# A change to a kernel

A Trainium2 kernel in raw Bass. Each change is traced through the code before it is run; then its result is given, and at the end why.

## The inputs

From the reference program:

~~~python
kernel_name = 'mk_xattn_ffn_d4_seqx_r8_3784f4'
~~~

The reference program's inputs, by name, type and shape:

~~~text
x: float32 [8, 256, 128]
ctx_1024: float32 [8, 512, 128]
fside_BxS2_0: float32 [8, 512]
mask_Bx1xSxS2_ik0: int32 [8, 1, 256, 512]
mask_BxS2_bf1: bool [8, 512]
L0_ffn_router_w: float32 [16, 128]
L0_ffn_router_b: float32 [16]
L0_ffn_w1: float32 [512, 128]
L0_ffn_b1: float32 [512]
L0_ffn_w2: float32 [128, 512]
L0_ffn_b2: float32 [128]
L1_xattn_Wv: float32 [128, 128]
L1_xattn_Wk: float32 [128, 128]
L1_xattn_Wq: float32 [128, 128]
L1_xattn_Wo: float32 [128, 128]
L1_xattn_bo: float32 [128]
L1_ffn_norm1_w: float32 [128]
L1_ffn_w1: float32 [512, 128]
L1_ffn_act_scale: float32 [1]
L1_ffn_act_bias: float32 [1]
L1_ffn_norm2_w: float32 [512]
L1_ffn_w2: float32 [128, 512]
L2_xattn_Wq: float32 [1024, 128]
L2_xattn_Wkv: float32 [2048, 128]
L2_xattn_Wout: float32 [128, 1024]
L2_xattn_b_out: float32 [128]
L2_ffn_wqkv: float32 [2, 128, 1536]
L2_ffn_q_scale: float32 [2, 64]
L2_ffn_k_scale: float32 [2, 64]
L2_ffn_wo: float32 [2, 512, 128]
L2_ffn_ln_g: float32 [2, 128]
L2_ffn_ln_b: float32 [2, 128]
L2_ffn_w1: float32 [2, 128, 682]
L2_ffn_b1: float32 [2, 682]
L2_ffn_w2: float32 [2, 341, 128]
L2_ffn_b2: float32 [2, 128]
L3_xattn_wq: float32 [128, 128]
L3_xattn_bq: float32 [128]
L3_xattn_wk: float32 [128, 128]
L3_xattn_bk: float32 [128]
L3_xattn_wv: float32 [128, 128]
L3_xattn_bv: float32 [128]
L3_xattn_wo: float32 [128, 128]
L3_xattn_bo: float32 [128]
L3_ffn_clip_x: float32 [1]
L3_ffn_clip_down: float32 [1]
L3_ffn_w_gate: float32 [352, 128]
L3_ffn_w_up: float32 [352, 128]
L3_ffn_w_down: float32 [128, 352]
~~~

## The kernel

This version passes the check below. Parts that the changes do not touch are left out, as marked.

~~~python
import numpy as np
import concourse.bass as bass
from concourse import mybir
from contextlib import ExitStack
F32 = mybir.dt.float32
BF16 = mybir.dt.bfloat16
I32 = mybir.dt.int32
U8 = mybir.dt.uint8
ACT = mybir.ActivationFunctionType
ALU = mybir.AluOpType
AX = mybir.AxisListType
P = 128
B = 8
D = 128
S = 256
KV = 512
TPB = S // P
CPB = KV // P
NT = B * TPB
PAIRS = B // 2
AHEAD = 2
HEADS = 16
# ... lines 23 to 26 left out
        self.sem = ctx.enter_context(nc.semaphore(name))
        self.before = 0
    def after(self, n):
        return self.sem, n + self.before
# ... lines 31 to 74 left out
        self.normed = sig("normed")
# ... lines 76 to 116 left out
        self.zeroed = sig("zeroed")
# ... lines 118 to 120 left out
        self.st_filled = sig("st_filled")
# ... lines 122 to 124 left out
        self.ones_ready = sig("ones_ready")
        self.ones_moved = sig("ones_moved")
# ... lines 127 to 188 left out
class Norm:
# ... lines 190 to 202 left out
        m, half = self.m, self.tiles // 2
# ... lines 204 to 212 left out
    def scale(self, dve, b, u, src):
        m = self.m
        for w, js in enumerate(self.halves):
            dve.wait_ge(*m.row_rstd.after(2 * b + w + 1))
            for j in js:
                dve.tensor_scalar(self.xn[u][:, j, :], src(j), self.mv[:, j, 0:1], self.rs[:, j:j + 1],
                                  ALU.subtract, ALU.mult).then_inc(m.normed.sem, 1)
    def pool(self, pool, b):
        m, half = self.m, self.tiles // 2
# ... lines 222 to 229 left out
def l0_cross_attention(m):
    nc, d, x, k = m.nc, m.dram, m.x, m.consts
    with ExitStack() as ctx:
        sb = lambda name, shape, dt=F32: sbuf(m, ctx, f"{name}_l0x", shape, dt)
        norm = Norm(m, ctx, NT, "l0x", buffers=1)
        ctxT = sb("ctxT", [P, (B + 1) * KV])
        rows = sb("rows", [P, (B + 1) * CPB, D])
# ... lines 237 to 240 left out
        pT = [sb(f"pT{j}", [P, CPB, P]) for j in range(TPB)]
# ... lines 242 to 244 left out
        s_ps = [psum(m, ctx, f"s_ps{j}_l0x", [P, KV]) for j in range(TPB)]
        t_ps = [psum(m, ctx, f"t_ps{j}_l0x", [P, KV]) for j in range(TPB)]
        y_ps = [psum(m, ctx, f"y_ps{u}_l0x", [P, TPB * D]) for u in range(2)]
        with nc.Block() as block:
# ... lines 249 to 259 left out
            def _(pool):
                pool.memset(xnT[:, B * S:], 0.0).then_inc(m.zeroed.sem, 1)
                norm.pool(pool, 0)
            @block.vector
            def _(dve):
                norm.vector(dve, 0, 0, lambda j: x[:, j, :])
                def find_max(b, u, j):
                    dve.wait_ge(*m.scores_ready.after(TPB * b + j + 1))
                    dve.tensor_reduce(nmax[:, u, j:j + 1], s_ps[j][:], AX.X, ALU.max, negate=True).then_inc(m.max_ready.sem, 1)
                for j in range(TPB):
                    find_max(0, 0, j)
                with dve.Fori(0, PAIRS) as i:
                    for u in range(2):
                        b = 2 * i + u
                        for j in range(TPB):
                            dve.wait_ge(*m.turned.after(TPB * b + j + 1))
                            dve.tensor_copy(pT[j][:].rearrange("p c t -> p (c t)"), t_ps[j][:]).then_inc(m.turned_copied.sem, 1)
# ... lines 277 to 288 left out
            def _(act):
# ... lines 290 to 294 left out
                act.wait_ge(*m.zeroed.after(1))
# ... lines 296 to 343 left out
def turn_all(m, pe, act, ring, first, src, dst, at0=0):
    for f in range(NT // 4):
        at = first(at0 + f)
        if pe is not None:
            pe.wait_ge(*m.normed.after(4 * f + 4))
# ... lines 349 to 355 left out
def l0_block_ffn(m):
# ... lines 357 to 361 left out
    with ExitStack() as ctx:
        sb = lambda name, shape, dt=F32: sbuf(m, ctx, f"{name}_l0f", shape, dt)
# ... lines 364 to 383 left out
        with nc.Block() as block:
# ... lines 385 to 395 left out
            def _(pool):
                pool.memset(chosenT[:], 0.0).then_inc(m.zeroed.sem, 1)
# ... lines 398 to 434 left out
            def _(act):
# ... lines 436 to 442 left out
                act.wait_ge(*m.zeroed.after(1))
# ... lines 444 to 503 left out
def head_attention(m, tag, hd, wq, wk, wv, wo, bo, bq=None, bk=None, bv=None, mask=None, key_mask=None, key_bias=None):
    nc, d, x, k = m.nc, m.dram, m.x, m.consts
    small = hd == D // HEADS
    G = 4 if small else 2
    NG = HEADS // G
# ... lines 509 to 516 left out
    masked = key_bias is None
    TURNS = B * S // 512
    DEEP, RING = (4, 2) if small else (2, 4)
# ... lines 520 to 526 left out
    after = {LAST: 2, SUMS: 3, OUT: 13} if small else {LAST: 1, SUMS: 2, OUT: 9}
# ... lines 528 to 535 left out
    assert max(after[f] for f in range(Q, V)) < UNITS - DEEP and max(after[f] for f in range(GROUP)) < UNITS - 1
    with ExitStack() as ctx:
        norm = Norm(m, ctx, NT, tag, buffers=1)
        sb = lambda name, shape, dt=F32: sbuf(m, ctx, f"{name}_{tag}", shape, dt)
# ... lines 540 to 555 left out
        pT = [sb(f"pT{n}", [P, G, CPB, S]) for n in range(2)]
        o = [sb(f"o{u}", [P, NG, S]) for u in range(2)]
        padded, first_zeros, later_zeros, zeros = [], [], [], [o[1][:], xnT[:, B * S:], nothing[:], invT[:]]
        if small:
            PAIR = HEADS // 2
            kT = [sb(f"kT{u}", [P, PAIR, KV], BF16) for u in range(2)]
# ... lines 562 to 564 left out
            parts = sb("parts", [P, 3, KV + S], BF16)
# ... lines 566 to 570 left out
            STACK = [(0, 0, 0), (8, 0, 1), (16, 1, 0), (24, 1, 1), (48, 0, 2), (56, 2, 0)]
# ... lines 572 to 598 left out
        s_ps = [psum(m, ctx, f"s_ps{n}_{tag}", [P, KV]) for n in range(DEEP)]
        t_ps = [psum(m, ctx, f"t_ps{n}_{tag}", [P, KV]) for n in range(2)]
        if not small:
            folds = s_ps + t_ps
            QUART = HEADS // 4
# ... lines 604 to 614 left out
        def unit_pT(n):
            h, j = divmod(n, TPB)
            return pT[h // G % 2][:, h % G, :, j * P:(j + 1) * P]
        cols512 = lambda f: slice(512 * f, 512 * f + 512)
        with nc.Block() as block:
            @block.sync
            def _(sp):
# ... lines 622 to 645 left out
                if small:
                    sp.wait_ge(*m.zeroed.after(NPADDED))
# ... lines 648 to 657 left out
                def stack(i, u):
                    b = 2 * i + u + 1
                    sp.wait_ge(*m.parts_split.after(2 * b + 1))
                    for w in range(2):
                        for row, _, of_k in STACK:
                            sp.dma_start(kT[1 - u][64 * w + row:64 * w + row + hd, :, :], parts[64 * w:64 * w + 64, of_k, 0:KV])\
                                .then_inc(m.stacked[1 - u].sem, 16)
                    if isinstance(i, int):
                        sp.wait_ge(*m.zeroed.after(NFIRST))
                    sp.wait_ge(*m.parts_split.after(2 * b + 2))
                    for w in range(2):
                        for row, of_q, _ in STACK:
                            sp.dma_start(q[1 - u][64 * w + row:64 * w + row + hd, w:HEADS:2, :],
                                         parts[64 * w:64 * w + 64, of_q, KV:KV + S]).then_inc(m.stacked[1 - u].sem, 16)
                if small:
                    sp.wait_ge(*m.zeroed.after(NK0))
                    stack(-1, 1)
                    sp.wait_ge(*m.zeroed.after(NFIRST + NLATER))
# ... lines 676 to 694 left out
            def _(pool):
                for t in padded + first_zeros[:1]:
                    pool.memset(t, 0.0).then_inc(m.zeroed.sem, 1)
                norm.pool(pool, 0)
                def split(i, u, side):
                    b = 2 * i + u + 1
                    src, cols = ((k_all[:], slice(0, KV)), (q_all[:, bass.ds(b * S, S)], slice(KV, KV + S)))[side]
                    at = 6 * b + 3 * side
                    nothing = zero[:, 0:cols.stop - cols.start]
                    pool.tensor_tensor(parts[:, 0, cols], src, nothing, ALU.add).then_inc(m.pool_step.sem, 1)
                    pool.wait_ge(*m.pool_step.after(at + 1))
                    pool.sem_inc(m.passed.sem, 1)
                    pool.tensor_tensor(rest[:, cols], src, parts[:, 0, cols], ALU.subtract).then_inc(m.pool_step.sem, 1)
                    pool.wait_ge(*m.pool_step.after(at + 2))
                    pool.tensor_tensor(parts[:, 1, cols], rest[:, cols], nothing, ALU.add).then_inc(m.pool_step.sem, 1)
                    pool.wait_ge(*m.pool_step.after(at + 3))
                    pool.tensor_tensor(parts[:, 2, cols], rest[:, cols], parts[:, 1, cols], ALU.subtract)\
                        .then_inc(m.parts_split.sem, 1)
                def split_inv(b):
                    part = lambda r: inv_parts[:, :, r, :]
                    heads = lambda t: t[:].rearrange("p (t h) -> p t h", h=HEADS)
# ... lines 716 to 723 left out
                if small:
                    pool.memset(first_zeros[1], 0.0).then_inc(m.zeroed.sem, 1)
                    pool.wait_ge(*m.zeroed.after(NK0))
                    pool.wait_ge(*ring.empty(*prepared(K)))
                    split(-1, 1, 0)
                    pool.memset(first_zeros[2], 0.0).then_inc(m.zeroed.sem, 1)
                    pool.wait_ge(*m.zeroed.after(NFIRST))
# ... lines 731 to 733 left out
                for t in later_zeros:
                    pool.memset(t, 0.0).then_inc(m.zeroed.sem, 1)
                pool.wait_ge(*m.zeroed.after(NFIRST + NLATER))
# ... lines 737 to 748 left out
            def _(dve):
# ... lines 750 to 766 left out
                if small:
                    for t in (v[0], v[1], pT[1]):
# ... lines 769 to 798 left out
                def convert_mask(i, u):
# ... lines 800 to 803 left out
                    else:
                        of = key_u8[:, bass.ds(b * KV, KV)].unsqueeze(1)
# ... lines 806 to 810 left out
                def maximum(i, u, n):
                    dve.wait_ge(*m.scores_ready.after(UNITS * (2 * i + u) + n + 1))
                    if n == 0:
                        dve.wait_ge(*(m.mask_ready.after(2 * i + u + 1) if masked else m.bias_moved[u].after(16 * (i + 1))))
                    dve.sem_inc(m.passed.sem, 1)
                    dve.tensor_tensor_reduce(out=minus_s[n % (2 * DEEP)][:], in0=s_ps[n % DEEP][:], in1=added(u, n), scale=-1.0, scalar=3e38,
                                             op0=ALU.add, op1=ALU.min, accum_out=nmax[:, u, n:n + 1]).then_inc(m.max_ready.sem, 1)
                if masked:
# ... lines 819 to 823 left out
                def attend(i, u, last=False):
                    b = 2 * i + u
                    for n in range(DEEP, UNITS + DEEP):
# ... lines 827 to 838 left out
                        if c == UNITS // 2 and masked:
# ... lines 840 to 849 left out
            def _(act):
                def drain(i, u, f, at, unused=False):
# ... lines 852 to 859 left out
                    if f == SUMS:
                        act.wait_ge(*ring.full(*at))
                        act.activation(invT[0:3 * HEADS, :], ring.bank(*at[1:])[0:3 * HEADS, 0:S], ACT.Copy).then_inc(ring.drains(*at[1:]), 1)
# ... lines 863 to 899 left out
                def exponential(i, u, n):
                    h, j = divmod(n, TPB)
                    act.wait_ge(*m.max_ready.after(UNITS * (2 * i + u) + n + 1))
                    act.activation(probs[n % (2 * DEEP)][:], minus_s[n % (2 * DEEP)][:], ACT.Exp, bias=nmax[:, u, n:n + 1], scale=-1.0,
# ... lines 904 to 927 left out
            def _(pe):
                def fold_bias():
                    pe.wait_ge(*m.loaded.after(16 * NLOAD))
                    pe.matmul(t_ps[0][0:1, 0:D], k["ones"][0:1, 0:1], bo_s[:], start=True, stop=False)
# ... lines 932 to 934 left out
                def group_outputs(i, u, f, at, halves=range(2)):
# ... lines 936 to 942 left out
                    for half in halves:
                        for c in range(half * CPB // 2, (half + 1) * CPB // 2):
                            for hh in range(G):
                                ins = pe.matmul(bank[W * hh:W * (hh + 1), 0:S], v[of][:, c, (G * g + hh) * W:(G * g + hh + 1) * W],
                                                pT[g % 2][:, hh, c, :], start=(c == 0), stop=(c == CPB - 1))
                    if 1 in halves:
                        ins.then_inc(ring.fills(*at[1:]), 1)
                def fill(i, u, f, at, unused=False):
# ... lines 951 to 956 left out
                    if f == SUMS:
                        pe.wait_ge(*m.inv_split.after(b + 1))
                        pe.wait_ge(*ring.free(*at))
                        for j in range(TPB):
                            ins = pe.matmul(bank[0:3 * HEADS, j * P:(j + 1) * P], inv_parts[:, j].rearrange("p r h -> p (r h)"), k["ident_bf"],
# ... lines 962 to 970 left out
                    elif f == OUT:
                        pe.wait_ge(*ring.free(*at))
                        pe.wait_ge(*ring.empty(at[0], at[1], at[2] + (order.index(OUT - 1) - order.index(OUT) if i is not PAIRS else -1)))
                        for j in range(TPB):
                            out = bank[:, j * D:(j + 1) * D]
                            pe.matmul(out, k["ones"][0:1, :], bo_s[:], start=True, stop=False)
# ... lines 977 to 998 left out
                def scores(i, u, n):
                    h, j = divmod(n, TPB)
                    out = s_ps[n % DEEP][:]
                    if small and n == 0:
                        pe.wait_ge(*m.stacked[u].after(16 * NSTACK * (i + 1)))
                    pe.matmul(out, q[u][:, h, j * P:(j + 1) * P], kT[u][:, h // 2, :] if small else ctxT[u][:], start=True, stop=True)\
# ... lines 1005 to 1008 left out
                else:
                    for n in range(4):
                        for h in range(QUART):
                            own, pair = slice(hd * (n % 2), hd * (n % 2 + 1)), n // 2 * QUART + h
                            ins = pe.matmul(folds[n][:, h * D:(h + 1) * D], wq_s[own, pair, :], wk_s[own, pair, :], start=True, stop=True)
                        ins.then_inc(m.weights_folded.sem, 1)
                for f in range(TURNS):
                    at = first(T0 + f)
                    pe.wait_ge(*m.normed.after(4 * f + 4))
# ... lines 1018 to 1040 left out
                pe.wait_ge(*m.zeroed.after(NFIRST + NLATER))
# ... lines 1042 to 1074 left out
        for s, n in ((m.loaded, 16 * NLOAD), (m.step, NSTEP), (m.ready_made, 1), (m.qk_loaded, 16 * NQK),
                     (m.zeroed, NFIRST + NLATER), (m.streamed[0], per_load * (PAIRS + 1)),
                     (m.streamed[1], per_load * (PAIRS + 1)), (m.mask_ready, B + 1 if masked else 0),
                     (m.bias_moved[0], 0 if masked else 16 * (PAIRS + 1)), (m.bias_moved[1], 0 if masked else 16 * (PAIRS + 1)),
# ... lines 1079 to 1085 left out
def pair_attention(m, tag, wq, wk, wv, wo, bo, bq=None, bk=None, bv=None, mask=None, mask_t=None, key_bias=None):
    nc, d, x, k = m.nc, m.dram, m.x, m.consts
    HD, PP = D // HEADS, HEADS // 2
    T = B * PP
    LEAD = 7
    NST, NV = 3, 2
# ... lines 1092 to 1101 stand in the diff
    for b in range(B):
        if b == 0:
            jobs += [(-100, 0, K, 0, 0), (-100, 1, XT, 0, 0), (-100, 2, Q, 0, 0)]
        elif b == 1:
            jobs += [(-LEAD, 0, XT, 1, 0), (-LEAD, 2, Q, 1, 0), (1 - LEAD, 0, K, 1, 0)]
# ... lines 1107 to 1116 left out
    with ExitStack() as ctx:
        sb = lambda name, shape, dt=F32: sbuf(m, ctx, f"{name}_{tag}", shape, dt)
# ... lines 1119 to 1121 left out
        xnT = [sb(f"xnT{u}", [P, S]) for u in range(2)]
        wq_s, wk_s, wv_s, wo_s, bo_s = sb("wq", [P, P]), sb("wk", [P, P]), sb("wv", [P, P]), sb("wo", [P, D]), sb("bo", [1, D])
        ctxT = [sb(f"ctxT{u}", [P, KV]) for u in range(3)]
# ... lines 1125 to 1131 stand in the diff
        nmax = [sb(f"nmax{u}", [P, TPB, 2, 4]) for u in range(2)]
        mrest = sb("mrest", [P, TPB, 2, 4])
        mparts = sb("mparts", [P, TPB, 2, 3, 4], BF16)
        mT = [sb(f"mT{u}", [24, S], BF16) for u in range(2)]
        pT = [sb(f"pT{u}", [P, 2, CPB, S]) for u in range(4)]
        o = [sb(f"o{u}", [P, 4, S]) for u in range(2)]
        inv = sb("inv", [P, TPB, HEADS])
# ... lines 1139 to 1141 left out
        if masked:
# ... lines 1143 to 1145 left out
            maskT_b = [sb(f"maskT_b{u}", [P, CPB, S], BF16) for u in range(2)]
        if biased:
            kb, kb_rest, kb_parts = sb("kb", [B, KV]), sb("kb_rest", [B, KV]), sb("kb_parts", [B, 3, KV], BF16)
            kb_rows = sb("kb_rows", [3 * B, KV], BF16)
        st_ps = [psum(m, ctx, f"st_ps{n}_{tag}", [P, 2, 512]) for n in range(2)]
        s_ps = [psum(m, ctx, f"s_ps{n}_{tag}", [P, KV]) for n in range(2)]
        pv_ps = psum(m, ctx, f"pv_ps_{tag}", [P, 512])
        misc = psum(m, ctx, f"misc_{tag}", [P, 512])
        NQK = 32 + (32 if bq is not None else 0) + (16 if biased else 0)
        NLOAD = 48 + (16 if bq is not None else 0)
        unit = lambda t, i: 4 * (t + LEAD) + i
# ... lines 1157 to 1166 left out
        def split_k(eng, step, at):
            split(eng, step, at, k_all[:], lambda r: parts[:, r, 0:KV], rest[:, 0:KV], zero[:], m.k_split)
        def split_q(eng, step, at):
            split(eng, step, at, q_all[:], lambda r: parts[:, r, KV:], rest[:, KV:], zero[:, 0:S], m.q_split)
        with nc.Block() as block:
            @block.sync
            def _(sp):
# ... lines 1174 to 1181 left out
                def stack_k(b):
                    sp.wait_ge(*m.k_split.after(b + 1))
                    if b >= NST:
                        sp.wait_ge(*m.st_filled.after(4 * PP * (b - NST + 1)))
                    for w in range(2):
                        for row, _, of_k in STACK:
                            sp.dma_start(kT[b % NST][64 * w + row:64 * w + row + HD, :, :], parts[64 * w:64 * w + 64, of_k, 0:KV])\
                                .then_inc(m.stack_landed[b % NST].sem, 16)
                    for w in range(2 if biased else 0):
                        if b == 0:
                            sp.wait_ge(*m.bias_moved[0].after(16))
                        sp.dma_start(kT[b % NST][64 * w + 48:64 * w + 51, :, :],
                                     kb_rows[3 * b:3 * b + 3, :].unsqueeze(1).to_broadcast([3, PP, KV]))\
                            .then_inc(m.stack_landed[b % NST].sem, 16)
                sp.dma_start(wk_s[:], wk).then_inc(m.qk_loaded.sem, 16)
                load_ctx(0)
                sp.dma_start(wq_s[:], wq).then_inc(m.qk_loaded.sem, 16)
                if bq is not None:
                    for dst, src in ((bk_s, bk), (bq_s, bq)):
                        sp.dma_start(dst[:], src.rearrange("o (p n) -> (o p) n", n=1)).then_inc(m.qk_loaded.sem, 16)
                if biased:
                    sp.dma_start(kb[:], key_bias).then_inc(m.qk_loaded.sem, 16)
                if masked:
# ... lines 1205 to 1216 stand in the diff
                stack_k(0)
                load_ctx(1)
                if masked:
# ... lines 1220 to 1224 left out
                    sp.dma_start(bv_s[:], bv.rearrange("o (p n) -> (o p) n", n=1)).then_inc(m.loaded.sem, 16)
                load_ctx(2)
                if masked:
# ... lines 1228 to 1242 stand in the diff
                        if 3 <= b:
                            sp.wait_ge(*m.misc_filled.after(number[V, b - 3, 0] + 1))
                            load_ctx(b)
# ... lines 1246 to 1248 left out
                    if b < B:
                        stack_q(b)
                        if masked and b >= 2:
                            sp.wait_ge(*m.mask_ready.after(b - 1))
                            load_mask(b)
                    if b <= B:
                        move_max(b - 1, 0)
                        if masked and 2 <= b < B:
# ... lines 1257 to 1259 left out
            def _(pool):
# ... lines 1261 to 1263 left out
                def convert_mask(b):
                    pool.wait_ge(*landed(m.mask_landed, b, 16))
                    if b >= 2:
                        for n in range(2):
                            pool.wait_ge(*m.s_drained[n].after(2 * PP * (b - 1)))
                    pool.tensor_scalar(mask_b[b % 2][:], mask_i[b % 2][:], 0.0, MASKED, ALU.is_equal, ALU.mult).then_inc(m.mask_ready.sem, 1)
                def convert_mask_t(b):
                    pool.wait_ge(*landed(m.mask_t_landed, b, 16))
                    if b >= 2:
                        pool.wait_ge(*m.st_filled.after(4 * PP * (b - 1)))
                    pool.tensor_scalar(maskT_b[b % 2][:], maskT_i[b % 2][:], 0.0, MASKED, ALU.is_equal, ALU.mult)\
                        .then_inc(m.mask_t_ready.sem, 1)
                def split_keys(b):
                    pool.wait_ge(*m.misc_drained.after(number[K, b, 0] + 1))
                    pool.wait_ge(*landed(m.stack_landed, b - 1, STACKED))
                    split_k(pool, m.pool_step, 6 * (b - 1) + 3 * (b == 1))
                def split_queries(b):
                    pool.wait_ge(*m.misc_drained.after(number[Q, b, 0] + 1))
                    pool.wait_ge(*landed(m.stack_landed, b - 1, STACKED))
                    split_q(pool, m.pool_step, 6 * (b - 1) + 3 * (b != 1))
                def split_max(b, half):
# ... lines 1285 to 1287 left out
                    if n >= 1:
                        pool.wait_ge(*m.misc_filled.after(number[MX, (n - 1) // 2, (n - 1) % 2] + 1))
                    part = lambda r: mparts[:, :, :, r, :]
# ... lines 1291 to 1303 stand in the diff
                for b in range(B):
                    if b >= 2:
                        order.append((8 * b - 20.9, power, (b,)))
                    if b >= 1:
                        order.append((8 * b - 17.5 if b > 1 else -5.5, split_keys, (b,)))
                        order.append((8 * b - 14.8 if b > 1 else -6.5, split_queries, (b,)))
                        if masked:
                            order.append((8 * b - 14.7 if b > 1 else -5.4, convert_mask, (b,)))
                    if masked:
# ... lines 1313 to 1317 left out
            def _(dve):
# ... lines 1319 to 1326 left out
                def scale(b):
# ... lines 1328 to 1330 left out
                    for j in range(TPB):
                        dve.tensor_scalar(xn[b % 2][:, j, :], x[:, TPB * b + j, :], mv[:, b, j, 0:1], rs[:, b, j:j + 1],
                                          ALU.subtract, ALU.mult).then_inc(m.normed.sem, 1)
                def maximum(t, i):
                    b, p = divmod(t, PP)
# ... lines 1336 to 1340 left out
                    if masked and i == 0 and p == 0:
# ... lines 1342 to 1344 left out
                    if masked:
                        dve.tensor_tensor_reduce(out=junk[n % 2][:], in0=s_ps[n % 2][:], in1=mask_b[b % 2][:, j, :], scale=-1.0, scalar=3e38,
                                                 op0=ALU.add, op1=ALU.min, accum_out=to).then_inc(m.s_drained[n % 2].sem, 1)
                    else:
                        dve.tensor_reduce(to, s_ps[n % 2][:], AX.X, ALU.max, negate=True).then_inc(m.s_drained[n % 2].sem, 1)
                def normalise(b, j):
                    heads = misc[:].rearrange("p (h w) -> p h w", w=32)
                    dve.wait_ge(*m.misc_filled.after(number[OT, b, j] + 1))
                    dve.reciprocal(inv[:, j, :], heads[:, :, HD]).then_inc(m.sums_inverted.sem, 1)
                    dve.wait_ge(*m.sums_inverted.after(TPB * b + j + 1))
                    dve.tensor_tensor(on[:, j, :].rearrange("p (h e) -> p h e", e=HD), heads[:, :, 0:HD],
                                      inv[:, j, :].unsqueeze(2).to_broadcast([P, HEADS, HD]), ALU.mult).then_inc(m.misc_drained.sem, 1)
                def add_output(b):
                    dve.wait_ge(*m.misc_filled.after(number[OUT, b, 0] + 1))
# ... lines 1359 to 1364 stand in the diff
                scale(0)
                dve.wait_ge(*m.zeroed.after(1))
                dve.wait_ge(*m.qk_loaded.after(NQK))
                if bq is not None:
                    dve.tensor_scalar(bq_s[:], bq_s[:], SC, None, ALU.mult).then_inc(m.ready_made.sem, 1)
                if biased:
# ... lines 1371 to 1380 left out
                for t in range(-LEAD, LAST_SLOT + 1):
                    for i in range(4):
                        if t + LEAD < T:
                            maximum(t + LEAD, i)
# ... lines 1385 to 1395 left out
            @block.scalar
            def _(act):
                def exponential(t, s):
# ... lines 1399 to 1405 stand in the diff
                    act.wait_ge(*m.pv_done.after(group + 1))
                    act.activation(o[b % 2][:, g, :], pv_ps[:, 0:S], ACT.Copy).then_inc(m.pv_copied.sem, 1)
                def drain(job, b, half):
# ... lines 1409 to 1425 left out
                        else:
                            act.activation(k_all[:], misc[:], ACT.Identity, bias=bk_s[:, 0:1]).then_inc(m.misc_drained.sem, 1)
                    if job == V:
# ... lines 1429 to 1435 stand in the diff
                        n = 2 * b + half
                        if n >= 2:
                            act.wait_ge(*landed(m.max_moved, n - 2, 32))
                        act.activation(mT[n % 2][:], misc[0:24, 0:S], ACT.Copy).then_inc(m.misc_drained.sem, 1)
# ... lines 1440 to 1442 left out
                    act.wait_ge(*m.qk_loaded.after(NQK))
                drain(K, 0, 0)
# ... lines 1445 to 1453 stand in the diff
                        if i == 0 and 0 <= t - 1 < T:
                            exponential(t - 1, 1)
# ... lines 1456 to 1463 left out
            def _(pe):
                def fill(job, b, half):
# ... lines 1466 to 1468 left out
                    if job == XT:
                        pe.wait_ge(*m.normed.after(TPB * (b + 1)))
# ... lines 1471 to 1486 left out
                    if job == MX:
                        pe.wait_ge(*m.max_split.after(2 * b + half + 1))
                        for j in range(TPB):
                            ins = pe.matmul(misc[0:24, j * P:(j + 1) * P], mparts[:, j].rearrange("p w r n -> p (w r n)"), k["ident_bf"],
# ... lines 1491 to 1498 left out
                    if job == OUT:
                        if bv is not None and b == 0:
                            pe.wait_ge(*m.turned_copied.after(1))
                        for j in range(TPB):
                            out = misc[:, j * D:(j + 1) * D]
# ... lines 1504 to 1526 stand in the diff
                    n = 4 * t + i
                    if p == 0 and i == 0:
# ... lines 1529 to 1536 stand in the diff
                    pe.wait_ge(*m.exp_done.after(2 * (2 * group + 1) + c // 2 + 1))
                    if c == 0:
# ... lines 1539 to 1542 left out
                    for hh in range(4):
                        ins = pe.matmul(pv_ps[32 * hh:32 * hh + 32, 0:S], v[b % NV][:, c, (4 * g + hh) * 32:(4 * g + hh + 1) * 32],
                                        pT[(2 * group + hh // 2) % 4][:, hh % 2, c, :], start=(c == 0), stop=(c == CPB - 1))
# ... lines 1546 to 1550 left out
                if bv is not None:
                    pe.wait_ge(*m.loaded.after(NLOAD))
                    pe.matmul(pv_ps[0:1, 0:D], k["ones"][0:1, 0:1], bo_s[:], start=True, stop=False)
                    pe.matmul(pv_ps[0:1, 0:D], bv_s[:], wo_s[:], start=False, stop=True).then_inc(m.turned.sem, 1)
                    pe.wait_ge(*m.turned_copied.after(1))
                for t in range(-LEAD, LAST_SLOT + 1):
                    for i in range(4):
# ... lines 1558 to 1566 stand in the diff
                            outputs((t - 2) // 2, 2 * (t % 2) + i // 2)
# ... lines 1568 to 1574 stand in the diff
                     (m.s_filled[0], 2 * T), (m.s_filled[1], 2 * T), (m.s_drained[0], 2 * T), (m.s_drained[1], 2 * T),
                     (m.st_filled, 4 * T), (m.exp_done, 2 * T), (m.pv_done, T // 2), (m.pv_copied, T // 2),
                     (m.misc_filled, len(jobs)), (m.misc_drained, len(jobs)), (m.sums_inverted, NT), (m.ready_made, int(bq is not None)),
# ... lines 1578 to 1581 left out
        for n, s in enumerate(m.stack_landed):
            s.before += STACKED * len(range(n, B, NST))
        if masked:
# ... lines 1585 to 1598 left out
def l1_bit_ffn(m):
# ... lines 1600 to 1605 left out
    with ExitStack() as ctx:
        sb = lambda name, shape, dt=F32: sbuf(m, ctx, f"{name}_l1f", shape, dt)
# ... lines 1608 to 1634 left out
        with nc.Block() as block:
# ... lines 1636 to 1656 left out
            def _(dve):
# ... lines 1658 to 1673 left out
                def quantise(s, n, at, tiles, rows, src, weight, r, dst, summed, width):
                    dve.tensor_tensor(r[:, rows, :], src[:, rows, :], weight[:].unsqueeze(1).to_broadcast([P, tiles, width]), ALU.mult)\
# ... lines 1676 to 1694 left out
                def round_rows(s, at, tiles, tile, r, dst, rows):
                    for j in range(tiles):
                        row = r[:, tile(j), :]
                        dve.tensor_scalar(row, row, qs[s][:, tile(j)], MAGIC, ALU.mult, ALU.add).then_inc(m.step.sem, 1)
                    dve.wait_ge(*m.step.after(at + tiles))
                    dve.tensor_scalar(dst[:, rows, :], r[:, rows, :], MAGIC, QMAX, ALU.subtract, ALU.min).then_inc(m.x_quantised.sem, 1)
                dve.wait_ge(*m.normed.after(NT))
                quantise(0, 1, SETUP, NT, slice(0, NT), xn, n1w, xr, xq, NT, D)
                round_rows(0, SETUP + 6, NT, lambda j: slice(j, j + 1), xr, xq, slice(0, NT))
                def quantise_hidden(i):
                    at = SETUP + 6 + NT + ROW_STEPS * i
                    rows = slice(0, TS) if isinstance(i, int) and i == 0 else bass.ds(TS * i, TS)
# ... lines 1707 to 1719 left out
            def _(act):
                for j in range(NT):
                    act.wait_ge(*m.normed.after(j + 1))
# ... lines 1723 to 1754 left out
            def _(pe):
                pe.wait_ge(*m.ready_made.after(1))
                pe.matmul(w_ps[:], k["ones"], wsum[:], start=True, stop=True).then_inc(m.max_spread.sem, 1)
                pe.wait_ge(*m.x_quantised.after(1))
                for u in range(2):
                    for j in range(NT // 2):
                        ins = pe.transpose(t_ps[u][:].bitcast(BF16)[:, j * P:(j + 1) * P], xq[:, u * NT // 2 + j, :], k["ident_bf"])
# ... lines 1762 to 1770 left out
                def output(i):
                    pe.wait_ge(*m.x_quantised.after(i + 2))
                    for u in range(2):
                        pe.wait_ge(*m.turned_copied.after(2 * i + u + 1))
                        for j in range(2):
                            for c in range(HC):
                                ins = pe.transpose(t_ps[u][:].bitcast(BF16)[:, (j * HC + c) * P:(j * HC + c + 1) * P],
                                                   hq[:, bass.ds(TS * i + 2 * u + j, 1), c * P:(c + 1) * P].rearrange("p t n -> p (t n)"),
                                                   k["ident_bf"])
# ... lines 1780 to 1800 left out
    half, tiles = D // 2, NT // 2
# ... lines 1802 to 1814 left out
def local_attention(m, layer):
    nc, d, x, k = m.nc, m.dram, m.x, m.consts
    NH, HD = 8, 64
    INNER = NH * HD
    NG = NH // 2
    BAND = 3 * P
    TILES = (slice(0, P), slice(P, BAND))
    DEEP, RING = 2, 4
# ... lines 1823 to 1831 left out
    after = {QK: 1, QK + 1: 1, QK + 2: 2, QK + 3: 2, LAST: 1, SUMS: 2, TURN: 1, TURN + 1: 3, TURN + 2: 3, TURN + 3: 4, SPREAD: 5,
             SPREAD + 1: 5, V: 4, V + 1: 6, OUT: 6}
# ... lines 1834 to 1840 left out
    with ExitStack() as ctx:
        sb = lambda name, shape, dt=F32: sbuf(m, ctx, f"{name}_l2a{layer}", shape, dt)
        wqkv = sb("wqkv", [P, 3 * INNER])
        wo = sb("wo", [P, NG, D])
        scales = sb("scales", [P, 2, HD])
        ta, tb = sb("ta", [P, 2, TPB, HD]), sb("tb", [P, 2, TPB, HD])
# ... lines 1847 to 1849 left out
        qk = sb("qk", [P, TPB, 2, NH, HD])
# ... lines 1851 to 1853 left out
        own, other = sb("own", [P, TPB, 2, NH, HD]), sb("other", [P, TPB, 2, NH, HD])
        q = [sb(f"q{u}", [P, NH, S]) for u in range(2)]
        kT = [sb(f"kT{u}", [P, NG, S]) for u in range(2)]
# ... lines 1857 to 1860 left out
        inv_parts = sb("inv_parts", [P, TPB, 3, HEADS], BF16)
# ... lines 1862 to 1864 left out
        pT = [sb(f"pT{n}", [P, 2, 3, P]) for n in range(2)]
# ... lines 1866 to 1868 left out
        s_ps = [psum(m, ctx, f"s_ps{n}_l2a{layer}", [P, 512]) for n in range(DEEP)]
# ... lines 1870 to 1877 left out
        def other_half(eng, j, w):
            for hf in range(2):
                to, of = slice(32 * hf, 32 * hf + 32), slice(32 - 32 * hf, 64 - 32 * hf)
                eng.tensor_tensor(other[:, j, w, :, to], qk[:, j, w, :, of], tb[:, w, j, to].unsqueeze(1).to_broadcast([P, NH, 32]),
                                  ALU.mult).then_inc(m.rotated.sem, 1)
        with nc.Block() as block:
# ... lines 1884 to 1892 left out
            def _(pool):
                zeros = [hT[:, B * S:], o[1][:], nothing[:], inv_parts[:], invT[:]] + [t[:] for t in q]
                for t in zeros:
                    pool.memset(t, 0.0).then_inc(m.zeroed.sem, 1)
                pool.memset(sums[:, 1], 1.0).then_inc(m.zeroed.sem, 1)
                pool.wait_ge(*m.ready_made.after(6))
                pool.sem_inc(m.passed.sem, 1)
                pool.wait_ge(*m.zeroed.after(8))
# ... lines 1901 to 1912 left out
                def rotate(b, at):
# ... lines 1914 to 1920 left out
                    for j in range(TPB):
                        cols = slice(j * 2 * NH, (j + 1) * 2 * NH)
# ... lines 1923 to 1937 left out
            def _(dve):
                shift_tokens(m, None, dve, None, ring, first, hb)
                dve.wait_ge(*m.loaded.after(64))
                for w, (a, bb) in enumerate((("rot_qa", "rot_qb"), ("rot_ka", "rot_kb"))):
                    sc = lambda lo, n: scales[:, w, lo:lo + n].unsqueeze(1).to_broadcast([P, TPB, n])
                    fa = k[a].rearrange("p (t e) -> p t e", e=HD)
                    fb = k[bb].rearrange("p (t e) -> p t e", e=HD)
                    dve.tensor_tensor(ta[:, w], fa, sc(0, HD), ALU.mult).then_inc(m.ready_made.sem, 1)
# ... lines 1946 to 1949 left out
                dve.memset(pT[(NG - 1) % 2][:], 0.0).then_inc(m.ready_made.sem, 1)
                dve.wait_ge(*m.zeroed.after(8))
                dve.sem_inc(m.passed.sem, 1)
                def sum_squares(b, j):
                    dve.wait_ge(*m.h_squared.after(TPB * b + j + 1))
                    dve.tensor_reduce(ss[:, j, :], sq[:, j].rearrange("p (h e) -> p h e", e=HD), AX.X, ALU.add)\
# ... lines 1956 to 1958 left out
                def own_part(b, j, at):
# ... lines 1960 to 1964 left out
                    dve.tensor_tensor(own[:, j], qk[:, j], ta[:, :, j, :].unsqueeze(2).to_broadcast([P, 2, NH, HD]), ALU.mult)\
                        .then_inc(m.step.sem, 1)
                def normalise(b, j):
# ... lines 1968 to 1978 left out
                    dve.tensor_tensor(heads, heads, rn[:, j * 2 * NH:(j + 1) * 2 * NH].unsqueeze(2).to_broadcast([P, 2 * NH, HD]),
                                      ALU.mult).then_inc(m.normed.sem, 1)
# ... lines 1981 to 2006 left out
                def maxima(i, u, n):
                    dve.wait_ge(*m.scores_ready.after(NH * (2 * i + u) + n + 1))
                    dve.sem_inc(m.passed.sem, 1)
                    for j, cols in enumerate(TILES):
                        dve.tensor_tensor_reduce(out=minus_s[n % (2 * DEEP)][:, cols], in0=s_ps[n % DEEP][:, cols], in1=k["band"][:, cols],
# ... lines 2012 to 2015 left out
                def attend(i, u, left=2):
                    b = 2 * i + u
                    at = lambda f: turn(i, u, f)
                    for n in range(DEEP, NH + DEEP):
# ... lines 2020 to 2025 left out
                        dve.tensor_copy(pT[c // 2 % 2][:, c % 2].rearrange("p c t -> p (c t)"), t_ps[c % 2][:, 0:BAND])\
# ... lines 2027 to 2046 left out
            def _(act):
# ... lines 2048 to 2052 left out
                def drain(i, u, f, at, unused=False):
# ... lines 2054 to 2062 left out
                    if TURN <= f < V and (f - TURN) % 2 == 0:
                        cols = slice((f - TURN) // 2 * P, ((f - TURN) // 2 + 1) * P)
# ... lines 2065 to 2067 left out
                        act.activation(q[1 - u][HD:P, 1:NH:2, cols], bank[HD:P], ACT.Copy).then_inc(ring.drains(*at[1:]), 1)
# ... lines 2069 to 2076 left out
                    if f == SUMS:
                        act.wait_ge(*ring.full(*at))
                        act.activation(invT[0:3 * HEADS, :], ring.bank(*at[1:])[0:3 * HEADS, 0:S], ACT.Copy).then_inc(ring.drains(*at[1:]), 1)
# ... lines 2080 to 2087 left out
                act.wait_ge(*m.zeroed.after(8))
# ... lines 2089 to 2126 left out
            def _(pe):
# ... lines 2128 to 2140 left out
                pe.wait_ge(*m.zeroed.after(8))
                def fill(i, u, f, at, prepares=None, unused=False):
# ... lines 2143 to 2155 left out
                    elif f < V:
                        j, w = divmod(f - TURN, 2)
                        pe.wait_ge(*m.normed.after(TPB * (b + 1) + j + 1))
# ... lines 2159 to 2245 left out
def gelu_ffn(m, layer):
# ... lines 2247 to 2252 left out
    with ExitStack() as ctx:
        sb = lambda name, shape, dt=F32: sbuf(m, ctx, f"{name}_l2f{layer}", shape, dt)
# ... lines 2255 to 2273 left out
        with nc.Block() as block:
# ... lines 2275 to 2334 left out
            def _(pe):
                shift_tokens(m, pe, None, None, ring, first, hb)
                for f in range(TURNS):
                    at = first(SHIFTS + f)
                    pe.wait_ge(*m.normed.after(4 * f + 4))
# ... lines 2340 to 2370 left out
def l2_local_transformer(m):
    nc, x = m.nc, m.x
    with ExitStack() as ctx:
        norm = Norm(m, ctx, NT, "l2t", buffers=1, dummies=TPB)
        y, m.y_padded = norm.xn[0], norm.padded[0]
        with nc.Block() as block:
# ... lines 2377 to 2380 left out
            def _(dve):
                norm.vector(dve, 0, 0, lambda j: x[:, j, :])
                dve.memset(m.y_padded[:, 0:TPB, :], 0.0).then_inc(m.zeroed.sem, 1)
                dve.wait_ge(*m.normed.after(NT))
                dve.wait_ge(*m.zeroed.after(1))
# ... lines 2386 to 2398 left out
def l3_quantised_ffn(m):
# ... lines 2400 to 2407 left out
    with ExitStack() as ctx:
        sb = lambda name, shape, dt=F32: sbuf(m, ctx, f"{name}_l3f", shape, dt)
# ... lines 2410 to 2428 left out
        with nc.Block() as block:
# ... lines 2430 to 2444 left out
            def _(dve):
# ... lines 2446 to 2487 left out
                dve.wait_ge(*m.normed.after(NT))
# ... lines 2489 to 2512 left out
                with dve.Fori(0, NB // 2) as i:
                    for u in range(2):
                        n = 2 * i + u
                        dve.wait_ge(*m.pv_done.after(n + 1))
                        dve.tensor_tensor(part[u][:], y_ps[u][:].rearrange("p (t d) -> p t d", d=D),
                                          dB[:].unsqueeze(1).to_broadcast([P, TB, D]), ALU.mult).then_inc(m.pv_copied.sem, 1)
# ... lines 2519 to 2639 left out
    half = np.arange(0, 64, 2, dtype=f)
# ... lines 2641 to 2699 left out
~~~

## The check

Each version is built for the chip and then run in the instruction-level simulator with its race detector on. The run must end, and the outputs must be finite and agree with the reference within bounds. A version can fail by a data race, a semaphore race, a deadlock, NaN or inf, wrong values, a read of memory that it has not written, or a refusal by the build. The simulator fills memory that was never written with NaN and refuses most reads of bytes that still belong to an earlier tile.

## Change 1, to the kernel above

~~~diff
--- before.py
+++ after.py
@@ -1092,10 +1092,11 @@
     biased, masked = key_bias is not None, mask is not None
     MASKED = -1e20
     STACK = [(0, 0, 0), (8, 0, 1), (16, 1, 0), (24, 1, 1), (32, 0, 2), (40, 2, 0)]
-    R1 = 48 + (3 if biased else 0)
-    R2 = R1 + 3
+    R0 = 48 + (3 if biased else 0)
+    R1 = 112
+    R2 = R1 + 6
     STACKED = 16 * (4 * len(STACK) + (2 if biased else 0))
-    ONES_MOVED = 16 * 2 * NST * (2 if biased else 1)
+    ONES_MOVED = 16 * NST * (4 if biased else 2)
     SC = HD ** -0.5
     XT, Q, K, V, MX, OT, ONT, OUT = range(8)
     jobs = []
@@ -1125,7 +1126,8 @@
         q_all, k_all = sb("q_all", [P, S]), sb("k_all", [P, KV])
         rest, parts, zero = sb("rest", [P, KV + S]), sb("parts", [P, 3, KV + S], BF16), sb("zero", [P, KV])
         kT = [sb(f"kT{u}", [P, PP, KV], BF16) for u in range(NST)]
-        q = [sb(f"q{u}", [P, PP, S], BF16) for u in range(NST)]
+        q = [sb(f"q{u}", [P, HEADS, S], BF16) for u in range(NST)]
+        nil = sb("nil", [16, KV], BF16)
         ones = sb("ones", [8, KV], BF16)
         v = [sb(f"v{u}", [P, CPB, HEADS * 32]) for u in range(NV)]
         junk = [sb(f"junk{u}", [P, KV]) for u in range(2)]
@@ -1205,12 +1207,14 @@
                     load_mask(0)
                 sp.wait_ge(*m.ones_ready.after(1))
                 for n in range(NST):
-                    for w in range(2):
-                        sp.dma_start(kT[n][64 * w + R1:64 * w + R2, :, :], ones[0:3, :].unsqueeze(1).to_broadcast([3, PP, KV]))\
+                    sp.dma_start(kT[n][R1:R2, :, :], ones[0:6, :].unsqueeze(1).to_broadcast([6, PP, KV])).then_inc(m.ones_moved.sem, 16)
+                    sp.dma_start(kT[n][R0:64, :, :], nil[0:64 - R0, :].unsqueeze(1).to_broadcast([64 - R0, PP, KV]))\
+                        .then_inc(m.ones_moved.sem, 16)
+                    if biased:
+                        sp.wait_ge(*m.zeroed.after(2 + n))
+                    for w in range(2 if biased else 0):
+                        sp.dma_start(q[n][64 * w + 48:64 * w + 51, w:HEADS:2, :], ones[0:3, 0:S].unsqueeze(1).to_broadcast([3, PP, S]))\
                             .then_inc(m.ones_moved.sem, 16)
-                        if biased:
-                            sp.dma_start(q[n][64 * w + 48:64 * w + 51, :, :], ones[0:3, 0:S].unsqueeze(1).to_broadcast([3, PP, S]))\
-                                .then_inc(m.ones_moved.sem, 16)
                 if biased:
                     sp.wait_ge(*m.bias_split.after(1))
                     sp.dma_start(kb_rows[:], kb_parts[:]).then_inc(m.bias_moved[0].sem, 16)
@@ -1228,15 +1232,16 @@
                     load_mask_t(1)
                 def stack_q(b):
                     sp.wait_ge(*m.q_split.after(b + 1))
+                    sp.wait_ge(*m.zeroed.after(1 + NST))
                     for w in range(2):
                         for row, of_q, _ in STACK:
-                            sp.dma_start(q[b % NST][64 * w + row:64 * w + row + HD, :, :], parts[64 * w:64 * w + 64, of_q, KV:])\
+                            sp.dma_start(q[b % NST][64 * w + row:64 * w + row + HD, w:HEADS:2, :], parts[64 * w:64 * w + 64, of_q, KV:])\
                                 .then_inc(m.stack_landed[b % NST].sem, 16)
                 def move_max(b, half):
                     n = 2 * b + half
                     sp.wait_ge(*m.misc_drained.after(number[MX, b, half] + 1))
                     for w in range(2):
-                        sp.dma_start(q[b % NST][64 * w + R1:64 * w + R2, 4 * half:4 * half + 4, :], mT[n % 2][12 * w:12 * w + 12, :])\
+                        sp.dma_start(q[b % NST][R1 + 3 * w:R1 + 3 * w + 3, 8 * half + w:8 * half + 8:2, :], mT[n % 2][12 * w:12 * w + 12, :])\
                             .then_inc(m.max_moved[n % 2].sem, 16)
                 for b in range(1, B + 2):
                     if b < B:
@@ -1291,13 +1296,16 @@
                     nothing = zero[:, 0:TPB * 8].rearrange("p (t w n) -> p t w n", t=TPB, w=2)
                     split(pool, m.inv_step, 3 * n, nmax[n % 2][:], part, mrest[:], nothing, m.max_split)
                 pool.memset(zero[:], 0.0).then_inc(m.zeroed.sem, 1)
+                pool.memset(q[0][:], 0.0).then_inc(m.zeroed.sem, 1)
                 power(0)
                 if masked:
                     convert_mask(0)
                 power(1)
+                for n in range(1, NST):
+                    pool.memset(q[n][:], 0.0).then_inc(m.zeroed.sem, 1)
                 for u in range(NV):
                     pool.memset(v[u][:], 0.0).then_inc(m.zeroed.sem, 1)
-                pool.wait_ge(*m.zeroed.after(1 + NV))
+                pool.wait_ge(*m.zeroed.after(1 + NST + NV))
                 for u in range(NV):
                     pool.memset(v[u][:].rearrange("p c (h w) -> p (c h) w", w=32)[:, :, HD:HD + 1], 1.0).then_inc(m.zeroed.sem, 1)
                 order = []
@@ -1359,6 +1367,7 @@
                     rows = x[:, TPB * b:TPB * (b + 1), :]
                     dve.tensor_tensor(rows, misc[:, 0:S].rearrange("p (t e) -> p t e", e=D), rows, ALU.add).then_inc(m.misc_drained.sem, 1)
                 moments(0)
+                dve.memset(nil[:], 0.0)
                 dve.memset(ones[:], 1.0).then_inc(m.ones_ready.sem, 1)
                 moments(1)
                 done = 0
@@ -1399,7 +1408,8 @@
                     act.wait_ge(*m.st_filled.after(4 * t + 2 * s + 2))
                     if t >= 4 and s == 0:
                         act.wait_ge(*m.pv_done.after((t - 4) // 2 + 1))
-                    act.activation(pT[t % 4][:, :, 2 * s:2 * s + 2, :].rearrange("p w c t -> p w (c t)"), st_ps[s][:], ACT.Exp)\
+                    act.activation(pT[t % 4][:, :, 2 * s:2 * s + 2, :].rearrange("p w c t -> p c w t"),
+                                   st_ps[s][:].rearrange("p c (w t) -> p c w t", w=2), ACT.Exp)\
                         .then_inc(m.exp_done.sem, 1)
                 def copy_outputs(group):
                     b, g = divmod(group, 4)
@@ -1429,7 +1439,7 @@
                         if b >= NV:
                             act.wait_ge(*m.pv_done.after(4 * (b - NV + 1)))
                         else:
-                            act.wait_ge(*m.zeroed.after(1 + 2 * NV))
+                            act.wait_ge(*m.zeroed.after(1 + NST + 2 * NV))
                         act.activation(v[b % NV][:].rearrange("p c (h w) -> p (c h) w", w=32)[:, :, 0:HD],
                                        misc[:].rearrange("p (n e) -> p n e", e=HD), ACT.Copy).then_inc(m.misc_drained.sem, 1)
                     if job == MX:
@@ -1445,9 +1455,10 @@
                 drain(XT, 0, 0)
                 drain(Q, 0, 0)
                 act.wait_ge(*m.q_split.after(1))
+                act.wait_ge(*m.zeroed.after(2))
                 for w in range(2):
                     for row, of_q, _ in STACK:
-                        act.dma_start(q[0][64 * w + row:64 * w + row + HD, :, :], parts[64 * w:64 * w + 64, of_q, KV:])\
+                        act.dma_start(q[0][64 * w + row:64 * w + row + HD, w:HEADS:2, :], parts[64 * w:64 * w + 64, of_q, KV:])\
                             .then_inc(m.stack_landed[0].sem, 16)
                 for t in range(-LEAD, LAST_SLOT + 1):
                     for i in range(4):
@@ -1504,23 +1515,21 @@
                             pe.matmul(out, k["ones"][0:1, :], bo_s[:], start=True, stop=False)
                             ins = pe.matmul(out, onT[:, j * P:(j + 1) * P], wo_s[:], start=False, stop=True)
                     ins.then_inc(m.misc_filled.sem, 1)
-                def transposed_scores(t, s, w):
+                def transposed_scores(t, s, e):
                     b, p = divmod(t, PP)
+                    c = 2 * s + e
                     if 2 * t + s - 1 > 0:
                         pe.wait_ge(*m.exp_done.after(2 * t + s - 1))
                     if masked:
                         if p == 0 and s == 0:
                             pe.wait_ge(*m.mask_t_ready.after(b + 1))
-                        pe.matmul(st_ps[s][:, w, :], k["ident_bf"], maskT_b[b % 2][:, 2 * s:2 * s + 2, :].rearrange("p c t -> p (c t)"),
-                                  start=True, stop=False)
+                        pe.matmul(st_ps[s][:, e, :].rearrange("p (w t) -> p w t", w=2), k["ident_bf"],
+                                  maskT_b[b % 2][:, c:c + 1, :].to_broadcast([P, 2, S]), start=True, stop=False)
                     if s == 0 and p % 4 == 0:
                         pe.wait_ge(*landed(m.max_moved, 2 * b + p // 4, 32))
-                    rows = slice(64 * w, 64 * w + R2)
-                    for e in range(2):
-                        c = 2 * s + e
-                        ins = pe.matmul(st_ps[s][:, w, e * S:(e + 1) * S], kT[b % NST][rows, p, c * P:(c + 1) * P], q[b % NST][rows, p, :],
-                                        start=not masked, stop=not masked or e == 1)
-                    ins.then_inc(m.st_filled.sem, 1)
+                    pe.matmul(st_ps[s][:, e, :], kT[b % NST][0:R2, p, c * P:(c + 1) * P],
+                              q[b % NST][0:R2, 2 * p:2 * p + 2, :].rearrange("p w t -> p (w t)"), start=not masked, stop=True)\
+                        .then_inc(m.st_filled.sem, 1)
                 def scores(t, i):
                     b, p = divmod(t, PP)
                     j, w = divmod(i, 2)
@@ -1529,8 +1538,7 @@
                         pe.wait_ge(*landed(m.stack_landed, b, STACKED))
                     if n >= 2:
                         pe.wait_ge(*m.s_drained[n % 2].after(n // 2))
-                    rows = slice(64 * w, 64 * w + R1)
-                    pe.matmul(s_ps[n % 2][:], q[b % NST][rows, p, j * P:(j + 1) * P], kT[b % NST][rows, p, :], start=True, stop=True)\
+                    pe.matmul(s_ps[n % 2][:], q[b % NST][0:R1, 2 * p + w, j * P:(j + 1) * P], kT[b % NST][0:R1, p, :], start=True, stop=True)\
                         .then_inc(m.s_filled[n % 2].sem, 1)
                 def outputs(group, c):
                     b, g = divmod(group, 4)
@@ -1558,9 +1566,9 @@
                         if 0 <= t < T:
                             if t == 0 and i == 0:
                                 pe.wait_ge(*m.ones_moved.after(ONES_MOVED))
-                            transposed_scores(t, i // 2, 1 - i % 2)
+                            transposed_scores(t, i // 2, i % 2)
                         if t + LEAD < T:
-                            if biased and t == -LEAD and i == 0:
+                            if t == -LEAD and i == 0:
                                 pe.wait_ge(*m.ones_moved.after(ONES_MOVED))
                             scores(t + LEAD, i)
                         if i % 2 and t >= 2 and (t - 2) // 2 < T // 2:
@@ -1568,7 +1576,7 @@
                         for job, b, half in filled_at.get((t, i), []):
                             fill(job, b, half)
         for s, n in ((m.loaded, NLOAD), (m.qk_loaded, NQK), (m.row_stats, NT), (m.row_moments, NT), (m.var_eps, B), (m.row_rstd, B),
-                     (m.normed, NT), (m.ones_ready, 1), (m.ones_moved, ONES_MOVED), (m.zeroed, 1 + 2 * NV),
+                     (m.normed, NT), (m.ones_ready, 1), (m.ones_moved, ONES_MOVED), (m.zeroed, 1 + NST + 2 * NV),
                      (m.step, 6 + 3 * biased), (m.pool_step, 6 * (B - 1)), (m.k_split, B), (m.q_split, B), (m.bias_split, int(biased)), (m.bias_moved[0], 16 * biased),
                      (m.inv_step, 6 * B), (m.max_split, 2 * B), (m.max_moved[0], 32 * B), (m.max_moved[1], 32 * B),
                      (m.mask_ready, B if masked else 0), (m.mask_t_ready, B if masked else 0),
~~~

### Trace

1. The hunks, in order.
- Constants: R0 = 48 or 51, R1 = 112, R2 = 118, and ONES_MOVED = 16·3·(4 or 2).
- Tiles: `q` grows from 8 to 16 head columns, and `nil` is new.
- SP setup: ones go to kT rows R1:R2, nil to rows R0:64, and if biased, ones to q rows 64w+48:64w+51.
- `stack_q` waits on zeroed and writes strided head columns. `move_max` writes rows 112+3w.
- Pool: q memsets, and zeroed counts moved by NST. DVE: a memset of `nil`.
- ACT: the exponential is permuted, the V wait count changes, and the q[0] stack waits on zeroed.
- PE: `transposed_scores` works per chunk over rows 0:118, and `scores` works over rows 0:112. The ones_moved wait is made unconditional, and the final zeroed count changes.

2. Rows without a key bias. STACK has six entries of 8 rows. The w=0 keys fill 0:48 and the w=1 keys 64:112. nil fills 48:64 (16 rows, and `nil` has 16). Ones fill 112:118 (6 of the 8 rows of `ones`). Every row 0:118 of kT is therefore written before PE passes ONES_MOVED and STACKED. In q, the memset covers all 128 rows, the stacks overwrite rows 0:48 of even heads and 64:112 of odd heads, and the maxima go to 112:115 (even) and 115:118 (odd). An even head meets zeros at 64:112 and at 115:118, so the two-heads-in-one contraction is right.

3. Zeroed counts. The Pool order is zero=1, q[0]=2, q[1]=3, q[2]=4, v=5,6, v ones=7,8. ACT waits for 2 before stacking q[0]. `stack_q` waits for 1+NST=4. Pool waits for 1+3+2=6 before the ones columns, and ACT waits for 1+3+4=8 before V. The closing list also says 8. These agree.

4. ones_moved. Unbiased, two DMAs per n give 3·2·16=96=16·3·2. Biased, four per n give 192=16·3·4. Does the early wait at t=-7 deadlock? SP issues these DMAs after `ones_ready`, which needs only DVE's memset after `moments(0)`. In the biased case SP also needs zeroed 3 and 4, which follow `power(1)`. The bodies of `power` and `moments` are left out, but `moments(1)` stands in DVE's stream before `scale(0)`, and nothing printed there waits on SP's later work.

5. The `nil` memset has no increment. The following `dve.memset(ones[:], 1.0).then_inc(m.ones_ready.sem, 1)` is on the same queue. The Trainium skill calls the VectorE queue strict FIFO, and its DRAIN keeps the next op from starting until the pipe empties, but it warns that this is not a data-visibility fence. No VectorE instruction reads nil, but SP's DMA does, and its only guard is the increment of the later, equally wide memset ([8, 512] against [16, 512] bf16). The later op's completion reasonably covers the earlier one, so a small risk remains.

6. PSUM. `st_ps[s][:, e, :]` is 512 fp32, which is 2 KiB and one bank. Masked, the mask matmul writes 2×256 columns with start=True, and the key matmul then adds all 512 with start=False. Unmasked, start=True appears once per bank. st_filled still rises four times per t. For t=0, s=0, calls i=0,1 give e=0,1 and count 2, which is what ACT awaits (4·0+0+2). At the last t=63, s=1, ACT awaits 256=4T. The exponential reads c, w, t and writes `p c w t` into pT, so pT[w, c] receives chunk 2s+e. This matches `outputs`.

7. The max move. half=1, w=1 selects columns 9:16:2, which are 9, 11, 13, 15. The 12 source rows match 3×4 destination rows. `landed(m.max_moved, 2b+p//4, 32)` precedes the reads. SP writes rows 112 and up while `scores` reads rows 0:112, so those are disjoint.

8. Space. q adds 3·8·256·2=12288 bytes and nil adds 1024. The total cannot be formed from the printed lines. The printed large tiles (pT 32768, kT 24576, q 24576, v 16384 bytes) leave wide room below about 208 KiB.

9. Rows with a key bias. R0 grows to 51, but `R1 = 112` does not. The unchanged `stack_k` writes `kT[b % NST][64 * w + 48:64 * w + 51, :, :]` from `kb_rows`. For w=1 that is rows 112:115. The setup DMA writes ones into `kT[n][R1:R2, :, :]`, rows 112:118. Do these collide? Yes, in rows 112, 113 and 114 across all 8 pair columns. Before the change R1 was 51 within each half, giving 51:54 and 115:118, clear of the bias rows.

10. Is the pair ordered? SP issues the ones DMA with ones_moved, then waits on bias_split, moves kb_rows, and calls `stack_k(0)`, which waits for k_split 1 and bias_moved 16. Neither carries ones_moved, which only PE awaits in the printed lines. Could one queue supply the order? The Trainium skill says two DMAs through one engine or queue are not ordered and completion is not FIFO; only the full semaphore is. The two writes to kT[0][112:115] may therefore race.

11. Values, if the bias lands last. `transposed_scores` over 0:118 multiplies an even head's max parts (q rows 112:115) by bias rows instead of ones, so the even heads' exponent is wrong. `scores` over 0:112 also drops the odd heads' bias from the maximum. Odd heads in the transposed product come out right, because q rows 112:115 are ones there.

12. Is the biased path taken? The calls of `pair_attention` are left out. The function carries bias tiles, bias_split, bias_moved and its own ones DMAs, and the change edits that path with care, which suggests a layer with a key bias. This remains the uncertainty.

13. Ranking. With a biased call, the unordered double write of kT[0] rows 112:115 comes before any output comparison, and wrong even heads would follow. Without one, the riskiest new access is the DMA from nil, closed by the later ones memset's increment, and the rest holds. The forecast is a data race on the biased layer.

Verdict before the run: it fails with a data race (chance of passing: 36 in 100).

### Result

The version produced NaN or inf.

~~~text
NonfiniteError: dt.float32@st_ps0_l3x_set:[[1024, 128], [1, 1024]]_acted has 26896 nonfinite elements, 20.52001953125%
~~~

## Trying a fix

Steps 9 and 11 found it: st_ps0_l3x is chunk pair s=0 entering ACT.Exp, and 26896 of its 128·1024 results are nonfinite, likely overflow once bias replaces ones at 112:115. The maxima must start above the upper bias rows, at 64 + R0: 115 biased, 112 otherwise.

~~~diff
--- before.py
+++ after.py
@@ -1094,5 +1094,5 @@
     STACK = [(0, 0, 0), (8, 0, 1), (16, 1, 0), (24, 1, 1), (32, 0, 2), (40, 2, 0)]
     R0 = 48 + (3 if biased else 0)
-    R1 = 112
+    R1 = 64 + R0
     R2 = R1 + 6
     STACKED = 16 * (4 * len(STACK) + (2 if biased else 0))
~~~

With a bias, ones and maxima take rows 115:121, clear of the bias at 112:115; `scores` then reads 0:115, both bias blocks included. `ones` has the needed six rows, and no DMA count or tile size changes. Without a bias the bounds stay 112 and 118. The remaining risk is a hidden race, chiefly the `nil` memset covered only by the later increment on VectorE; in-order completion should make it acceptable. Chance of passing: 85 in 100.

The patched version passed the check.

The run confirms the cause: without a bias `64 + R0` is still 112, so only a biased call can have changed. It does not prove the overflow arithmetic or that `nil` is safely ordered, and the patched version was not run on a chip. The patch cures the fault and adds no order; the packed layout stays, with three more contraction rows in biased calls. One shared bias block at 48:51 would be another place to mend.

## Why change 1 failed

The rule comes from the code: each contraction row must pair the intended operands. Before the change `R1` was computed from the bias width, which kept the maxima clear of the bias in each half; the constant lost that link.

For even heads the replaced ones turn −max into roughly bias × (−max). Rows 48:51 still add the bias itself, so the exponent is about the score plus bias × (1 − max). A strongly negative bias makes that large and positive wherever the maximum exceeds 1, and `ACT.Exp` returns inf. Neither the bias nor the maxima are printed, so this last step is likely.

A chip would compute the same wrong product wherever the bias lands last. For batches from 3 on, the wait on `st_filled` orders the bias after the ones.

The trace in hindsight. Step 9 found the overlap and step 11 the wrong even-head product, but step 11 stopped at "the even heads' exponent is wrong". It did not work out the sign and size of a product that can overflow under `ACT.Exp`.

Step 13 then ranked "the unordered double write" as met first. Steps 10 and 13 assumed without checking that the detector objects to two DMA writes issued from one queue; the message shown names no race. The Trainium skill's page "DMA: Bandwidth & Descriptors" does say that two DMAs through the same engine are not ordered, but also that each engine's increment lands only after every earlier write from that SDMA engine, and SP waits for `bias_moved` 16, of a DMA it issued between the two.

Step 10 also looked only at `kT[0]`. For every b the bias is issued after setup's ones, and for b≥3 `sp.wait_ge(*m.st_filled.after(4 * PP * (b - NST + 1)))`, behind PE's `ones_moved` wait, orders it. Those later batches needed no race to get bad values.

The doubt in step 12 is settled by the passing run. The recounts in steps 3, 4, 7 and 8 hold. The `nil` memset of step 5 is unchanged in the patched version.

To carry over. When a packed contraction layout changes from per-half rows to shared rows, list every writer of each row, including unchanged helpers, and form the product with its other operand. If an extra term reaches an `Exp`, work out its sign and size before ranking the symptom.
